# A change to a kernel

A Trainium2 kernel in Tile. Each change is traced through the code before it is run; then its result is given, and at the end why.

## The inputs

From the reference program:

~~~python
kernel_name = 'mk_cond_seq_d4_seqx_r8_4514a8'
~~~

The reference program's inputs, by name, type and shape:

~~~text
x: float32 [32, 128, 144]
cond_1152: float32 [32, 144]
L0_cond_w_mod: float32 [144, 864]
L0_cond_b_mod: float32 [864]
L0_cond_w_qkv: float32 [144, 432]
L0_cond_b_qkv: float32 [432]
L0_cond_g_q: float32 [9]
L0_cond_g_k: float32 [9]
L0_cond_w_proj: float32 [144, 144]
L0_cond_b_proj: float32 [144]
L0_cond_w1: float32 [144, 576]
L0_cond_b1: float32 [576]
L0_cond_w2: float32 [576, 144]
L0_cond_b2: float32 [144]
L1_cond_P: float32 [144, 64]
L1_cond_W: float32 [2016, 144]
L1_cond_b: float32 [2016]
L2_cond_W_qkv: float32 [144, 432]
L2_cond_b_qkv: float32 [432]
L2_cond_W_proj: float32 [144, 144]
L2_cond_b_proj: float32 [144]
L2_cond_W_fc1: float32 [144, 576]
L2_cond_b_fc1: float32 [576]
L2_cond_W_fc2: float32 [576, 144]
L2_cond_b_fc2: float32 [144]
L2_cond_W_ada: float32 [144, 864]
L2_cond_b_ada: float32 [864]
L3_cond_w_adaln: float32 [144, 864]
L3_cond_b_adaln: float32 [864]
L3_cond_w_qkv: float32 [144, 432]
L3_cond_b_qkv: float32 [432]
L3_cond_w_proj: float32 [144, 144]
L3_cond_b_proj: float32 [144]
L3_cond_w_gate: float32 [144, 4]
L3_cond_w1: float32 [4, 144, 576]
L3_cond_b1: float32 [4, 576]
L3_cond_w2: float32 [4, 576, 144]
L3_cond_b2: float32 [4, 144]
~~~

## The kernel

This version passes the check below. Parts that the changes do not touch are left out, as marked.

~~~python
from collections import defaultdict
from contextlib import ExitStack
import concourse.bass as bass
import concourse.tile as tile
from concourse import mybir
from concourse._compat import with_exitstack
F32 = mybir.dt.float32
U32 = mybir.dt.uint32
AF = mybir.ActivationFunctionType
ALU = mybir.AluOpType
AX = mybir.AxisListType
PSUM = bass.MemoryType.PSUM
DRAM = bass.MemoryType.DRAM
B, T, C = 32, 128, 144
KH = C // 2
CM, CR = 128, 16
NH, HD = 16, 9
FF = 4 * C
NFC = 5
D = 64
E = 4
G = 4
NG = B // G
EPS = 1e-6
SCALE = HD**-0.5
THETA = 2.0
# ... lines 27 to 33 stand in the diff
ROWS = (0, 2, 1, 3)
K_ID, K_MASK, K_SEL, K_TRI, K_SU, K_I2, K_LEV = 0, 128, 130, 138, 202, 346, 490
K_END = K_LEV + 6 * D
@with_exitstack
def tile_kernel(ctx: ExitStack, tc: tile.TileContext, a: dict, out: bass.AP):
    nc = tc.nc
    ctx.enter_context(tc.manual_schedule())
    const = ctx.enter_context(tc.tile_pool(name="const", bufs=1))
    small = ctx.enter_context(tc.tile_pool(name="small", bufs=4))
    work = ctx.enter_context(tc.tile_pool(name="work", bufs=2))
    dram = ctx.enter_context(tc.tile_pool(name="dram", bufs=1, space=DRAM))
    ps_s = ctx.enter_context(tc.tile_pool(name="ps_s", bufs=2, space=PSUM))
    ps_o = ctx.enter_context(tc.tile_pool(name="ps_o", bufs=1, space=PSUM))
    ps_m = ctx.enter_context(tc.tile_pool(name="ps_m", bufs=3, space=PSUM))
    def bank(shape, name):
        n = 1
        for s in shape[1:]:
            n *= s
        t = ps_m.tile([128, 512], F32, tag="m", name=name)
        v = t[: shape[0], :n]
        if len(shape) == 3:
            v = v.rearrange("p (a b) -> p a b", b=shape[2])
        elif len(shape) == 4:
            v = v.rearrange("p (a b c) -> p a b c", b=shape[2], c=shape[3])
        return v
    cst = const.tile([128, K_END], F32, name="cst")
    ident = cst[:, K_ID : K_ID + 128]
    rmask = cst[:, K_MASK : K_MASK + 2]
    sel = cst[:, K_SEL : K_SEL + 8]
    x_sb = const.tile([128, B, C], F32, name="x_sb")
    def load_x(g):
        nc.sync.dma_start(
            x_sb[:, g * G : (g + 1) * G, :],
            a["x"][g * G : (g + 1) * G].rearrange("b t c -> t b c"),
        )
    def load(pool, name, q=None):
        t = pool.tile(list(a[name].shape), F32, name=name)
# ... lines 71 to 73 left out
    pp = prep.enter_context(tc.tile_pool(name="prep", bufs=1))
    part = ExitStack()
    pm = part.enter_context(tc.tile_pool(name="prep_mod", bufs=1))
    cond = pp.tile([B, C], F32, name="cond")
# ... lines 78 to 83 left out
    gqk = const.tile([128, 2], F32, name="gqk")
    nc.scalar.dma_start(gqk, a["g"])
    w_mods = [load(pm, "L0_wmod")]
    load_x(0)
    class Block:
        pass
    def load_attn(pool, l, q=None):
        p = Block()
        for k in ("wqk", "wqkR", "wv", "wvR", "wproj"):
# ... lines 93 to 99 stand in the diff
    for l in ("L2", "L3"):
        w_mods.append(load(pm, f"{l}_wmod"))
    for g in range(1, NG):
        load_x(g)
    neghalf = const.tile([128, 8], F32, name="neghalf")
    nc.vector.memset(neghalf, -0.5)
    half = const.tile([128, 1], F32, name="half")
    nc.vector.memset(half, 0.5)
    before = const.tile([128, E, E], F32, name="before")
# ... lines 109 to 111 left out
        pattern=[[1, E], [-1, E]], channel_multiplier=0,
    )
    def ring(shape, name, n, fill):
        bufs = []
        for i in range(n):
            t = const.tile(shape, F32, name=f"{name}{i}")
            fill(t)
            bufs.append(t)
        state = {"i": 0}
        def take():
            state["i"] += 1
            return bufs[(state["i"] - 1) % n]
        return take
    def zeros(t):
        nc.gpsimd.memset(t, 0.0)
    def fill_v(t):
        nc.gpsimd.memset(t, 0.0)
        tv = t.rearrange("p (q r) s -> p q r s", r=2)
        for r in range(2):
            nc.gpsimd.memset(tv[:, :, r, r * SLOT + ONE : r * SLOT + ONE + 1], 1.0)
    def fill_qk(t):
# ... lines 133 to 143 stand in the diff
    csT = pp.tile([KH + 1, 2, B], F32, name="csT")
    pst = bank([KH + 1, 2, B], "ps_cs")
    for k in range(2):
        nc.tensor.transpose(pst[:, k, :], cs[:, k, :], ident[:B, :B])
    nc.vector.tensor_copy(csT, pst)
    gates = dram.tile([3, 2, B * C], F32, name="gates")
# ... lines 150 to 169 stand in the diff
        for c in range(2):
            for k in range(2):
                rows = slice(0, KH + k)
                nc.tensor.matmul(
                    psg[:, c, :], csT[rows, k, :], w[rows, k, MODC + c * C : MODC + (c + 1) * C],
                    start=k == 0, stop=k == 1,
                )
        gsb = pm.tile([B, 2 * C], F32, name=f"gsb{n}")
# ... lines 178 to 182 left out
    def load_gates(layer, g, n):
        t = work.tile([128, G, C], F32, tag=f"gates{n}", name=f"gates_{layer}_{g}_{n}")
        nc.sync.dma_start(
            t.rearrange("p b c -> p (b c)"),
            gates[layer, n, g * G * C : (g + 1) * G * C].partition_broadcast(128),
        )
        return t
    part.close()
# ... lines 191 to 204 stand in the diff
        u0 = pq.tile([128, D], F32, name="u0")
        ssa = pq.tile([128, D], F32, name="ssa")
        rca = pq.tile([128, D], F32, name="rca")
        tau = pq.tile([128, D], F32, name="tau")
        tri = cst[:, K_TRI : K_TRI + D]
        for j in range(D):
            n = C - j
            ps = bank([128, n + 1], f"ps_qr{j}")
            nc.tensor.matmul(
                ps, ident[:D, j : j + 1].to_broadcast([D, 128]), at[:D, j:], start=True, stop=True
            )
            row = small.tile([128, C + 1], F32, tag="qrr", name=f"qrr{j}", bufs=2)
# ... lines 217 to 220 left out
            junk = small.tile([128, C], F32, tag="qrj", name=f"qrj{j}", bufs=2)
            junk2 = small.tile([128, C], F32, tag="qrk", name=f"qrk{j}", bufs=2)
            first = row[:, 0:1].bitcast(U32)
            nc.scalar.activation(junk2[:, :n], ps[:, 1:], AF.Square, accum_out=ss)
            nc.vector.tensor_scalar(
                al.bitcast(U32), first, 0x7FFFFFFF, None, ALU.bitwise_and
            )
            nc.vector.tensor_scalar(
                sg.bitcast(U32), first, 0x80000000, 0x3F800000, ALU.bitwise_and, ALU.bitwise_or
# ... lines 230 to 247 left out
        idd = ident[:D, :D]
        v = pq.tile([D, C], F32, name="v")
        nc.vector.tensor_tensor(v, at[:D, :C], cst[:D, K_SU : K_SU + C], ALU.mult)
        dg = pq.tile([D, 2, D], F32, name="dg")
        nc.vector.tensor_tensor(dg[:, 0, :], u0[:D], idd, ALU.mult)
        nc.vector.tensor_tensor(dg[:, 1, :], tau[:D], idd, ALU.mult)
        nc.vector.tensor_tensor(v[:, :D], v[:, :D], dg[:, 0, :], ALU.add)
        tc_ = pq.tile([D, 1], F32, name="tauc")
        nc.vector.tensor_reduce(tc_, dg[:, 1, :], AX.X, ALU.add)
        ps = bank([KH, 2, D], "ps_vt")
        for k in range(2):
            nc.tensor.transpose(ps[:, k, :], v[:, k * KH : (k + 1) * KH], idd)
        vt = pq.tile([KH, 2, D], F32, name="vt")
        nc.scalar.copy(vt, ps)
        yield
        ps = bank([D, D], "ps_vv")
        for k in range(2):
            nc.tensor.matmul(ps, vt[:, k, :], vt[:, k, :], start=k == 0, stop=k == 1)
        ml = pq.tile([D, 6, D], F32, name="ml")
# ... lines 267 to 270 left out
        xs = pq.tile([D, 2, D], F32, name="xs")
        nc.vector.tensor_copy(xs[:, 0, :], idd)
        nc.vector.tensor_copy(xs[:, 1, :], idd)
        yield
        yt = pq.tile([D, D], F32, name="yt")
        for i in range(6):
            ps = bank([D, D], f"ps_yt{i}")
            nc.tensor.matmul(ps, ml[:, i, :], xs[:, 1, :], start=True, stop=True)
            nc.vector.tensor_copy(yt, ps)
            ps = bank([D, 2, D], f"ps_z{i}")
# ... lines 281 to 283 left out
            yield
        ps = bank([D, C], "ps_y")
        nc.tensor.matmul(ps, xs[:, 0, :], v, start=True, stop=True)
        y = pq.tile([D, C], F32, name="y")
        nc.vector.tensor_scalar(y, ps, tc_, None, ALU.mult)
        ps = bank([128, C], "ps_uT")
# ... lines 290 to 303 stand in the diff
        nc.gpsimd.memset(sgn, 1.0)
        nc.gpsimd.affine_select(
            out=sgn, in_=sgn, compare_op=ALU.is_ge, fill=-1.0, base=0,
            pattern=[[1, D]], channel_multiplier=-1,
        )
        def mat(name, tag=None):
            return pe.tile([128, NB2, D], F32, tag=tag or name, name=name)
        am = mat("am")
        i2b = cst[:, K_I2 : K_I2 + D].unsqueeze(1).to_broadcast([128, NB2, D])
        NI = 8
        for c in range(D // NI):
            wt = mat(f"wt{c}", ("pow3", "pow4", "even_lo", "odd_lo")[c % 4])[: KH + 1]
            wt = wt.rearrange("p (k i) d -> p k i d", k=2)
            nc.sync.dma_start(wt, a["W4"][:, :, c * NI : (c + 1) * NI, :])
            ps = bank([D, NI, B], f"ps_a{c}")
            for i in range(NI):
                for k in range(2):
                    rows = slice(0, KH + k)
                    nc.tensor.matmul(
                        ps[:, i, :], wt[rows, k, i, :], csT[rows, k, :], start=k == 0, stop=k == 1
                    )
            for h in range(2):
                nc.vector.tensor_tensor(
                    am[h * D : (h + 1) * D, :, c * NI : (c + 1) * NI].rearrange("p b i -> p i b"),
                    ps[:, :, h * NB2 : (h + 1) * NB2],
                    sgn[:, c * NI : (c + 1) * NI].unsqueeze(2).to_broadcast([D, NI, NB2]),
# ... lines 330 to 334 left out
        ps = bank([NB2, 2, D], "ps_norm")
        nc.tensor.transpose(ps.rearrange("b h d -> b (h d)"), rs_, ident)
# ... lines 337 to 344 left out
        nc.vector.tensor_tensor(
            vals[:, :, :NSQ], norm.unsqueeze(2).to_broadcast([NB2, 2, NSQ]), thr, ALU.is_gt
# ... lines 347 to 349 left out
        nc.vector.tensor_scalar_add(vals[:, :, NSQ : NSQ + 1], norm.unsqueeze(2), 1.0)
        ones = pe.tile([NB2, D], F32, name="ones")
        nc.gpsimd.memset(ones, 1.0)
        ps = bank([128, NB2, NSQ + 1], "ps_vals")
        for h in range(2):
            diag = pe.tile([NB2, NB2, NSQ + 1], F32, tag="diag", name=f"diag{h}")
            nc.vector.tensor_tensor(
                diag,
                vals[:, h, :].unsqueeze(1).to_broadcast([NB2, NB2, NSQ + 1]),
                ident[:NB2, :NB2].unsqueeze(2).to_broadcast([NB2, NB2, NSQ + 1]),
# ... lines 360 to 364 left out
        nc.vector.tensor_tensor(
            am, am, step[:, :, NSQ : NSQ + 1].to_broadcast([128, NB2, D]), ALU.mult
# ... lines 367 to 369 left out
        def product(ps, lhs, rhs, c):
            for b in range(NB4):
                for h in range(2):
                    rows = slice(h * D, (h + 1) * D)
                    nc.tensor.matmul(
                        ps[rows, b * D : (b + 1) * D],
                        lhs[rows, c * NB4 + b, :], rhs[rows, c * NB4 + b, :],
                        start=True, stop=True,
                    )
        def products(lhs, rhs, name, take):
            for c in range(2):
                ps = bank([128, 512], f"{name}_{c}")
                product(ps, lhs, rhs, c)
                take(
                    slice(c * NB4, (c + 1) * NB4), ps.rearrange("p (b d) -> p b d", d=D)
# ... lines 385 to 414 left out
        for t in range(NSQ):
            mask = step[:, :, t : t + 1].bitcast(U32).to_broadcast([128, NB2, D])
            for c in range(2):
                bs = slice(c * NB4, (c + 1) * NB4)
                pss = []
                for n, (x, y) in enumerate(((rotT, rot), (rot, rotT))):
                    ps = bank([128, 512], f"ps_sq{t}_{c}_{n}")
                    product(ps, x, y, c)
                    pss.append(ps.rearrange("p (b d) -> p b d", d=D))
                nc.vector.copy_predicated(rot[:, bs, :], mask[:, bs, :], pss[0])
                nc.vector.copy_predicated(rotT[:, bs, :], mask[:, bs, :], pss[1])
# ... lines 426 to 428 left out
    def prep_rot(rotT):
        for b in range(0, NB2, 2):
            ps = bank([128, 2, C], f"ps_ru{b}")
            for i in range(2):
                for h in range(2):
                    rows = slice(h * D, (h + 1) * D)
                    nc.tensor.matmul(
                        ps[rows, i, :], rotT[rows, b + i, :], uT[rows, :], start=True, stop=True
                    )
            nc.scalar.copy(rotU[:, b : b + 2, :], ps)
            yield
    PARAMS = {0: L0}
    st = defaultdict(dict)
    gr = defaultdict(dict)
    def of(s):
        layer, b = divmod(s, B)
# ... lines 445 to 452 stand in the diff
        nc.vector.bn_stats(bs, x_sb[:, b, :])
        nc.vector.bn_aggr(mv, bs)
        nc.gpsimd.tensor_scalar(rs[:, 0:1], mv[:, 1:2], 1.0, EPS, ALU.mult, ALU.add)
        nc.gpsimd.tensor_tensor(rs[:, 0:1], rs[:, 0:1], neghalf[:, :1], ALU.pow)
        nc.gpsimd.tensor_scalar(rs[:, 1:2], mv[:, 0:1], -1.0, 0.0, ALU.mult, ALU.add)
        xh = work.tile([128, CM], F32, tag="xh", name=f"xh_{kind}_{s}", bufs=4)
# ... lines 459 to 484 stand in the diff
        return slice(32 * i, 32 * i + 32)
    def project(g, kind, w, wR, ms, name):
        hM, hR = gr[g][f"hM_{kind}"], gr[g][f"hR_{kind}"]
        pss = [bank([128, G * T], f"{name}_{m}") for m in ms]
        for ps, m in zip(pss, ms):
            nc.tensor.matmul(ps, w[:, m : m + 128], hM, start=True, stop=False)
        for k, (ps, m) in enumerate(zip(pss, ms)):
            nc.tensor.matmul(
                ps, wR[rows4(k), m : m + 128], hR[rows4(k)], start=False, stop=True
            )
        return pss
    def by_token(g, kind, i0, n, w, wR, name):
        hM, hR = gr[g][f"hM_{kind}"], gr[g][f"hR_{kind}"]
# ... lines 498 to 504 stand in the diff
            name = f"{g[0]}_{g[1]}"
            gr[g]["qT"] = work.tile([128, 2, G * T], F32, tag="qT", name=f"qT_{name}")
            gr[g]["kT"] = work.tile([128, 4, G * T], F32, tag="kT", name=f"kT_{name}")
        return gr[g]["qT"], gr[g]["kT"]
    def qk_chunks(g, t):
        p = PARAMS[g[0]]
        qT, kT = qk_tiles(g)
        q, k = project(
            g, "a", p.wqk, p.wqkR, (t * 128, 256 + t * 128), f"ps_qk_{g[0]}_{g[1]}"
# ... lines 514 to 518 left out
    def qk0_project(s):
        layer, b, g, i = of(s)
        ps = by_token(g, "a", i, 1, L0.wqk, L0.wqkR, f"ps_qk_{s}")[:, 0, :]
        raw = work.tile(QS, F32, tag="qkraw", name=f"qkraw_{s}")
        sq = work.tile(QS, F32, tag="qksq", name=f"qksq_{s}", bufs=1)
        nc.scalar.copy(raw.rearrange("p s d -> p (s d)"), ps)
        nc.scalar.activation(sq.rearrange("p s d -> p (s d)"), ps, AF.Square, scale=1.0 / 3.0)
        st[s]["raw"], st[s]["sq"] = raw, sq
    def qk0_variance(s):
        va = small.tile([128, 32], F32, tag="qkv", name=f"qkv_{s}")
        nc.vector.tensor_reduce(va, st[s].pop("sq"), AX.X, ALU.add)
        nc.gpsimd.tensor_scalar(va, va, 1.0, EPS, ALU.mult, ALU.add)
        st[s]["va"] = va
    def qk0_power(s, n):
        va = st[s]["va"][:, 8 * n : 8 * n + 8]
        nc.gpsimd.tensor_tensor(va, va, neghalf, ALU.pow)
    def qk0_divide(s):
        qk = take_qk()
        nc.vector.tensor_tensor(
            qk[:, :, :HD], st[s].pop("raw"), st[s].pop("va").unsqueeze(2).to_broadcast(QS), ALU.mult
        )
        st[s]["qk"] = qk
    def qk0_T(s):
        layer, b, g, i = of(s)
        qT, kT = qk_tiles(g)
        qk = st[s].pop("qk")
        cols = slice(i * T, (i + 1) * T)
        ps = bank([128, 4, T], f"ps_qkT_{s}")
        for n in range(4):
            nc.tensor.transpose(
                ps[:, n, :], qk[:, 8 * n : 8 * n + 8, :].rearrange("p s d -> p (s d)"), ident
# ... lines 550 to 553 left out
    def values(g, i0):
        p = PARAMS[g[0]]
        ps = by_token(g, "a", i0, 2, p.wv, p.wvR, f"ps_v_{g[0]}_{g[1]}_{i0}")
        v = take_v()
        vv = v.rearrange("p (q r) s -> p q (r s)", r=2)
        src = ps.rearrange("p b (q r d) -> p (b q) r d", r=2, d=HD)
        nc.scalar.copy(vv[:, :, :HD], src[:, :, 0, :])
        nc.vector.tensor_copy(vv[:, :, 48 : 48 + HD], src[:, :, 1, :])
        for i in range(2):
            st[g[0] * B + g[1] * G + i0 + i]["v"] = v[:, i * NH : (i + 1) * NH, :]
    def largest(s):
        layer, b, g, i = of(s)
        cols = slice(i * T, (i + 1) * T)
        ps = bank([128, T], f"ps_nm_{s}")
        nc.tensor.transpose(ps, st[s].pop("nm"), ident)
        q2 = work.tile([128, 2, T], F32, tag="q2", name=f"q2_{s}")
        nc.vector.tensor_tensor(
            q2, gr[g]["qT"][:, :, cols], ps.unsqueeze(1).to_broadcast([128, 2, T]), ALU.add
        )
        st[s]["q2"] = q2
    def scores(s, w, n):
        mm = ([], [])
        if s is not None:
            layer, b, g, i = of(s)
            qT, kT = gr[g]["qT"], gr[g]["kT"].rearrange("p (r t) n -> p r t n", t=2)
            cols = slice(i * T, (i + 1) * T)
            ps = ps_s.tile([128, 2, 4 * T], F32, tag="s", name=f"ps_s_{s}_{n}")
            if n == 0:
                st[s]["nm"] = take_nm()
            for t in range(2):
                for e in range(2):
                    rows = rows4(2 * n + e)
                    o = ps[:, e, :].rearrange("p (r t k) -> p r t k", r=2, t=2)[:, :, t, :]
                    mm[0].append((o, qT[rows, t, cols], kT[rows, :, t, cols]))
        if w is not None:
            layer, b, g, i = of(w)
            kT, q2 = gr[g]["kT"], st[w]["q2"]
            cols = slice(i * T, (i + 1) * T)
            pw = ps_s.tile([128, 2, 4, T], F32, tag="s", name=f"ps_w_{w}_{n}")
            for k in range(4):
                for e in range(2):
                    rows = rows4(2 * (1 - n) + e)
                    mm[1].append((pw[:, e, k, :], kT[rows, k, cols], q2[rows, k % 2, :]))
        order = []
        for t in range(2):
            order += mm[0][2 * t : 2 * t + 2] + mm[1][4 * t : 4 * t + 4]
        for o, x, y in order:
            nc.tensor.matmul(o, x, y, start=True, stop=True)
        if s is not None:
            nmv = st[s]["nm"].rearrange("p (q s) -> p q s", s=SLOT)
            nc.vector.tensor_reduce(
                nmv[:, 4 * n : 4 * n + 4, ONE : ONE + 2],
                ps.rearrange("p j (r t k) -> p (j r) t k", r=2, t=2), AX.X, ALU.max, negate=True,
            )
        if w is not None:
            pr = work.tile([128, 8, T], F32, tag="pr", name=f"pr_{w}_{n}", bufs=4)
            nc.scalar.activation(pr, pw.rearrange("p j s q -> p (j s) q"), AF.Exp, scale=SCALE)
            st[w]["pr", 1 - n] = pr
    def weigh(s):
        ot = ps_o.tile([128, 512], F32, tag="o", name=f"ps_o_{s}")
        st[s]["ot"] = ot
        po = ot[:, : 2 * T].rearrange("p (t q) -> p t q", t=2)
        v, prs = st[s].pop("v"), [st[s].pop(("pr", n)) for n in range(2)]
        for t in range(2):
            for r in range(2):
                for j in ROWS:
                    nc.tensor.matmul(
                        po[rows4(j), t, :], v[:, 4 * j + 2 * t + r, :],
# ... lines 622 to 624 left out
        on = work.tile([128, 2, T], F32, tag="on", name=f"on_{s}")
        nc.scalar.copy(on, po)
        st[s]["on"] = on
    def sums(s):
        den = st[s]["ot"][:, 2 * T : 2 * T + 16].rearrange("p (t s) -> p t s", t=2)
        for t in range(2):
            nc.tensor.matmul(den[:, t, :], st[s]["on"][:, t, :], sel, start=True, stop=True)
        rd = small.tile([128, 2, 8], F32, tag="rd", name=f"rd_{s}")
        nc.vector.reciprocal(rd, den)
        rdx = work.tile([128, 2, 8, SLOT], F32, tag="rdx", name=f"rdx_{s}")
        nc.vector.tensor_copy(rdx, rd.unsqueeze(3).to_broadcast([128, 2, 8, SLOT]))
        st[s]["rdx"] = rdx
    def divide(s):
        po = st[s]["ot"][:, : 2 * T].rearrange("p (t q) -> p t q", t=2)
        rdx = st[s].pop("rdx")
        for t in range(2):
            nc.tensor.transpose(po[:, t, :], rdx[:, t, :, :].rearrange("p s c -> p (s c)"), ident)
        oT = work.tile([128, 2, T], F32, tag="oT", name=f"oT_{s}")
        nc.vector.tensor_tensor(oT, st[s].pop("on"), po, ALU.mult)
        st[s]["oT"] = oT
    def residual(b, ps, gate, name):
        t = work.tile([128, C], F32, tag="res", name=f"res_{name}", bufs=3)
        nc.vector.tensor_tensor(t, ps, gate, ALU.mult)
        nc.gpsimd.tensor_tensor(x_sb[:, b, :], x_sb[:, b, :], t, ALU.add)
    def project_out(s):
        layer, b, g, i = of(s)
        oT, w = st[s].pop("oT"), PARAMS[layer].wproj
        ps = bank([128, C], f"ps_pj_{s}")
# ... lines 653 to 705 stand in the diff
        rows = slice(0, D) if n < NG // 2 else slice(D, 128)
# ... lines 707 to 713 stand in the diff
            b = n * G + i
            ps = bank([128, C], f"ps_d_{b}")
            nc.tensor.matmul(ps, zT[rows, i, :], rotU[rows, b % NB2, :], start=True, stop=True)
            nc.vector.tensor_tensor(x_sb[:, b, :], x_sb[:, b, :], ps, ALU.add)
    def expert_weights(g):
        ps = by_token(g, "m", 0, G, L3.wgate, L3.wgateR, f"ps_g_{g[1]}")
        sh = [128, G, E]
        sh4 = [128, G, E, E]
        lg = small.tile(sh, F32, tag="lg", name=f"lg_{g[1]}", bufs=2)
        cw = small.tile(sh, F32, tag="cw", name=f"cw_{g[1]}", bufs=2)
        rank = small.tile(sh, F32, tag="rank", name=f"rank_{g[1]}", bufs=2)
        one = small.tile([128, G, 1], F32, tag="one", name=f"one_{g[1]}", bufs=2)
        gt = small.tile(sh4, F32, tag="gt", name=f"gt_{g[1]}", bufs=2)
        eq = small.tile(sh4, F32, tag="eq", name=f"eq_{g[1]}", bufs=2)
        nc.vector.tensor_copy(lg, ps)
        other = lg.unsqueeze(2).to_broadcast(sh4)
        own = lg.unsqueeze(3).to_broadcast(sh4)
        nc.vector.tensor_tensor(gt, other, own, ALU.is_gt)
        nc.vector.tensor_tensor(eq, other, own, ALU.is_equal)
        nc.vector.tensor_tensor(eq, eq, before.unsqueeze(1).to_broadcast(sh4), ALU.mult)
# ... lines 734 to 737 left out
        nc.vector.tensor_tensor(lg, lg, one.to_broadcast(sh), ALU.subtract)
        nc.scalar.activation(lg, lg, AF.Exp)
        nc.vector.tensor_tensor(cw, lg, rank, ALU.mult)
        nc.vector.tensor_reduce(one, cw, AX.X, ALU.add)
        nc.vector.reciprocal(one, one)
        nc.vector.tensor_tensor(cw, cw, one.to_broadcast(sh), ALU.mult)
# ... lines 744 to 753 stand in the diff
        w = gr[g]["cw"][:, i, e : e + 1]
        if e == 0:
            nc.vector.tensor_scalar(acc[:, i, :], ps, w, None, ALU.mult)
        else:
            nc.vector.scalar_tensor_tensor(acc[:, i, :], ps, w, acc[:, i, :], ALU.mult, ALU.add)
    def moe_out(g):
        acc, n = gr[g]["acc"], g[1]
        xg = x_sb[:, n * G : (n + 1) * G, :]
        nc.gpsimd.tensor_tensor(acc, acc, gr[g]["gm"], ALU.mult)
        nc.gpsimd.tensor_tensor(xg, xg, acc, ALU.add)
        nc.sync.dma_start(out[n * G : (n + 1) * G].rearrange("b t c -> t b c"), xg)
    late = L3 = None
    experts = []
    def load_late():
        nonlocal late, L3
        prep.close()
        late = ctx.enter_context(tc.tile_pool(name="late", bufs=1))
        q = nc.sync
        PARAMS[1] = L2 = load_attn(late, "L2", q)
        load_mlp(late, L2, "L2", q)
        PARAMS[2] = L3 = load_attn(late, "L3", q)
        for k in ("wgate", "wgateR"):
            setattr(L3, k, load(late, f"L3_{k}", q))
        for e in range(2):
            p = Block()
# ... lines 779 to 785 stand in the diff
        qr, ex = prep_qr(), prep_expm()
        rotT = None
        while qr or ex:
            if qr and next(qr, qr) is qr:
                qr = None
            if ex:
                said = next(ex, ex)
                if said is ex:
                    ex = None
                elif said is not None:
# ... lines 796 to 798 left out
    GAP = 3
    first = (0, B + GAP, 2 * B + GAP)
    at_tick = {first[l] + b: l * B + b for l in range(3) for b in range(B)}
    gaps = defaultdict(list)
    def put(tick, gap, f, *args):
        gaps[tick, gap].append((f, args))
    for layer in range(3):
        ahead = 8 if layer == 0 else 6
        for n in range(NG):
            g = (layer, n)
            t0 = first[layer] + n * G
            for i in range(G):
                s = layer * B + n * G + i
                if layer == 1 and i == 0:
# ... lines 813 to 819 stand in the diff
                    put(t0 + i - 3, "b", qk0_project, s)
                    put(t0 + i - 3, "c", qk0_variance, s)
                    put(t0 + i - 3, "c", qk0_power, s, 0)
                    put(t0 + i - 3, "d", qk0_power, s, 1)
                    put(t0 + i - 2, "a", qk0_power, s, 2)
# ... lines 825 to 846 stand in the diff
                put(t0 + 12, "b", moe_out, g)
    for e in (2, 3):
        put(first[3 - e] + B + 6, "c", lambda e=e: replace_mlp(PARAMS[3 - e], e))
    prep_gen = prepare()
    last_prep = first[1] - 9
    def fill(tick, gap):
        for f, args in gaps.pop((tick, gap), ()):
            f(*args)
        if gap in ("b", "c", "d")[tick < 0 :] and late is None:
            if next(prep_gen, 0) == 0:
                load_late()
            elif (tick, gap) == (last_prep, "d"):
                for _ in prep_gen:
                    pass
                load_late()
    for tick in range(-10, first[2] + B + 14):
        s0, s1, s2 = (at_tick.get(tick - k) for k in range(3))
        for layer in range(3):
            for n in range(NG):
                if tick == first[layer] + n * G:
# ... lines 867 to 887 stand in the diff
_ATTN = {
    "L0": ("L0_cond_w_qkv", "L0_cond_b_qkv", "L0_cond_w_proj", "L0_cond_b_proj"),
    "L2": ("L2_cond_W_qkv", "L2_cond_b_qkv", "L2_cond_W_proj", "L2_cond_b_proj"),
    "L3": ("L3_cond_w_qkv", "L3_cond_b_qkv", "L3_cond_w_proj", "L3_cond_b_proj"),
}
_MOD = {
    "L0": ("L0_cond_w_mod", "L0_cond_b_mod"),
# ... lines 895 to 897 left out
def constants():
    import numpy as np
    p = np.arange(128)
    c = np.zeros((128, K_END), np.float32)
# ... lines 902 to 904 left out
    c[np.arange(8) * SLOT + ONE, K_SEL + np.arange(8)] = 1.0
    j = np.arange(D)
    c[:, K_TRI : K_TRI + D] = -1.0 * ((p % D)[:, None] > j[None, :])
    c[:, K_SU : K_SU + C] = (p % D)[:, None] < np.arange(C)[None, :]
    c[p, K_I2 + p % D] = 1.0
    for level in range(6):
        n = 1 << level
        rows, cols = np.arange(D)[:, None] // n, j[None, :] // n
        c[:D, K_LEV + level * D : K_LEV + (level + 1) * D] = (rows % 2 == 0) & (cols == rows + 1)
    return c
def kernel(**inputs):
    import numpy as np
    import concourse.bacc as bacc
    from concourse.bass_utils import run_bass_kernel_spmd
    inputs = {k: np.asarray(v) for k, v in inputs.items()}
    arrays = {"x": inputs["x"], "cond": inputs["cond_1152"]}
    arrays["PT"] = np.ascontiguousarray(inputs["L1_cond_P"].T)
    arrays["consts"] = constants()
    h = np.arange(NH)
    hj, ht, hr = h // 4, h // 2 % 2, h % 2
    d = np.arange(HD)
    def halves(w, b):
        out = np.zeros((KH + 1, 2, w.shape[1]), w.dtype)
# ... lines 928 to 939 stand in the diff
        if name == "L0":
            to = (HD * (8 * ht + 2 * hj + hr)[:, None] + d).ravel()
            n = C
        else:
            to = ((128 * ht + 32 * hj + SLOT * hr)[:, None] + d).ravel()
            n = 256
        wqk, bqk = np.zeros((C, 2 * n), w.dtype), np.zeros(2 * n, w.dtype)
        for i in range(2):
            wqk[:, i * n + to] = w[:, i * C + src]
# ... lines 949 to 966 stand in the diff
        mlp(f"L3_{e}", *(inputs[f"L3_cond_{k}"][e] for k in ("w1", "b1", "w2", "b2")))
    w = inputs["L3_cond_w_gate"]
    main_and_rest("L3_wgate", w, np.zeros(E, w.dtype))
    for name, (wn, bn) in _MOD.items():
# ... lines 971 to 984 stand in the diff
        arrays[f"{name}_wmod"] = halves(wm, bm)
    g = np.zeros((128, 2), inputs["L0_cond_g_q"].dtype)
    for i, k in enumerate(("L0_cond_g_q", "L0_cond_g_k")):
        g.reshape(8, SLOT, 2)[:, :HD, i] = inputs[k]
    arrays["g"] = g
    W, bias = inputs["L1_cond_W"], inputs["L1_cond_b"]
    iu, ju = np.triu_indices(D, k=1)
    w4 = np.zeros((KH + 1, 2, D, D), W.dtype)
    cols = W.T.reshape(2, KH, -1).transpose(1, 0, 2)
    for i, j in ((iu, ju), (ju, iu)):
        w4[:KH, :, i, j] = cols
        w4[KH, 1, i, j] = bias
    arrays["W4"] = w4
    nc = bacc.Bacc("TRN2", target_bir_lowering=False, num_devices=1)
    feeds, aps = {}, {}
    for k, v in arrays.items():
        v = np.ascontiguousarray(v)
        feeds[f"in_{k}"] = v
        aps[k] = nc.dram_tensor(f"in_{k}", v.shape, mybir.dt.from_np(v.dtype), kind="ExternalInput").ap()
    out = nc.dram_tensor("out_x", (B, T, C), F32, kind="ExternalOutput").ap()
# ... lines 1005 to 1008 left out
~~~

## The check

Each version is built for the chip and then run in the instruction-level simulator with its race detector on. The run must end, and the outputs must be finite and agree with the reference within bounds. A version can fail by a data race, a semaphore race, a deadlock, NaN or inf, wrong values, a read of memory that it has not written, or a refusal by the build. The simulator fills memory that was never written with NaN and refuses most reads of bytes that still belong to an earlier tile. Tile gives a tile its slot at its first write; tiles of one tag take their slots in the order in which the code first writes them, while other ready work may be reordered; a deadlock over slots is found when the kernel is built. The race detector takes semaphore waits and drains, with what follows from them, as order. Queue order serves between TensorE's matmuls and transposes, except in the row-tile case below; on another engine it does not order a compute instruction's write after an earlier compute instruction's read, whatever the distance. It also counts as data races, when nothing orders them, two engines on one PSUM bank and 32-partition quadrant, reads included; two matmuls from different row tiles of one tiling mode into one bank and quadrant; and two Pool instructions in which different Q7 cores both read or both write the same 16 partitions, the cores being counted from each operand's start partition. A wait on an engine's compute instruction covers its earlier compute instructions. Most reads of SBUF or PSUM bytes last written under another tensor's name are refused, padding included.

## Change 1, to the kernel above

~~~diff
--- before.py
+++ after.py
@@ -27,7 +27,7 @@
 NSQ = 18
 NB2 = B // 2
 SH_A, SH_M, SC_A, SC_M = range(4)
-MODC = 4 * (CM + 64)
+MODC = 4 * (CM + 32)
 SLOT = 16
 ONE = HD
 TINY = 1e-18
@@ -93,7 +93,7 @@
             setattr(p, k, load(pool, f"{l}_{k}", q))
         return p
     def load_mlp(pool, p, l, q=None):
-        for k in ("w1", "w1R", "w2", "b2"):
+        for k in ("w1", "w1R", "w2"):
             setattr(p, k, load(pool, f"{l}_{k}", q))
     L0 = load_attn(const, "L0")
     load_mlp(const, L0, "L0")
@@ -133,11 +133,14 @@
         nc.gpsimd.memset(t, 0.0)
         for i in range(2):
             nc.gpsimd.memset(t[:, 16 + 8 * i : 24 + 8 * i, ONE + i : ONE + i + 1], 1.0)
-    take_xr = ring([128, G, 64], "xr", 4, zeros)
+    def fill_h(t):
+        nc.gpsimd.memset(t[:, 4], 0.0)
+        nc.gpsimd.memset(t[64:65, 4], 1.0)
+    take_xr = ring([128, 128], "xr", 8, zeros)
     take_nm = ring([128, 128], "nm", 2, zeros)
     take_qk = ring([128, 32, SLOT], "qkn", 2, fill_qk)
     take_v = ring([128, 2 * NH, 32], "vaug", 2, fill_v)
-    take_h = ring([128, NFC, G, T], "hid", 1, lambda t: None)
+    take_h = ring([128, NFC, G, T], "hid", 1, fill_h)
     cs = pp.tile([B, 2, KH + 1], F32, name="cs")
     nc.vector.memset(cs[:, :, KH : KH + 1], 1.0)
     nc.scalar.activation(cs[:, :, :KH], cond.rearrange("b (k p) -> b k p", p=KH), AF.Silu)
@@ -150,20 +153,22 @@
     modM, modR = [], []
     for n, w in enumerate(w_mods):
         mm = const.tile([128, 4, B], F32, name=f"modM{n}")
-        mr = const.tile([64, 4, B], F32, name=f"modR{n}")
+        mr = const.tile([128, 4, B], F32, name=f"modR{n}")
         ps = bank([128, 8, B], f"ps_mod{n}")
         for c in range(8):
-            m, at0 = (CM, (c % 4) * 192) if c < 4 else (64, (c % 4) * 192 + CM)
+            at0 = (c % 4) * (CM + 32)
             for k in range(2):
                 rows = slice(0, KH + k)
-                nc.tensor.matmul(
-                    ps[:m, c, :], w[rows, k, at0 : at0 + m], csT[rows, k, :],
-                    start=k == 0, stop=k == 1,
-                )
+                if c < 4:
+                    wc = w[rows, k, at0 : at0 + CM]
+                else:
+                    wc = w[rows, k, at0 + CM : at0 + CM + 32]
+                    wc = wc.unsqueeze(1).to_broadcast([KH + k, 4, 32])
+                nc.tensor.matmul(ps[:, c, :], wc, csT[rows, k, :], start=k == 0, stop=k == 1)
         nc.vector.tensor_copy(mm[:, :2, :], ps[:, :2, :])
         nc.vector.tensor_scalar_add(mm[:, 2:, :], ps[:, 2:4, :], 1.0)
-        nc.vector.tensor_copy(mr[:, :2, :], ps[:64, 4:6, :])
-        nc.vector.tensor_scalar_add(mr[:, 2:, :], ps[:64, 6:8, :], 1.0)
+        nc.vector.tensor_copy(mr[:, :2, :], ps[:, 4:6, :])
+        nc.vector.tensor_scalar_add(mr[:, 2:, :], ps[:, 6:8, :], 1.0)
         modM.append(mm)
         modR.append(mr)
         psg = bank([B, 2, C], f"ps_gate{n}")
@@ -191,14 +196,14 @@
     g2 = const.tile([128, 1], F32, name="g2")
     nc.vector.tensor_scalar(g2, gqk[:, 0:1], gqk[:, 1:2], None, ALU.mult)
     wm = pp.tile([128, 32], F32, name="wm")
-    for w, n in ((L0.wqk, 128), (L0.wqkR, 64)):
+    for w, n in ((L0.wqk, 128), (L0.wqkR, 128)):
         wh = w.rearrange("p (s d) -> p s d", d=HD)
         nc.vector.tensor_reduce(wm[:n], wh, AX.X, ALU.add)
         nc.vector.tensor_scalar(wm[:n], wm[:n], 1.0 / HD, None, ALU.mult)
         nc.vector.tensor_tensor(wh, wh, wm[:n].unsqueeze(2).to_broadcast([n, 32, HD]), ALU.subtract)
     uT = const.tile([128, C], F32, name="uT")
     uM = const.tile([128, D], F32, name="uM")
-    uR = const.tile([32, D], F32, name="uR")
+    uR = const.tile([128, D], F32, name="uR")
     rotU = const.tile([128, NB2, C], F32, name="rotU")
     def prep_qr():
         pq = prep.enter_context(tc.tile_pool(name="prep_qr", bufs=1))
@@ -290,14 +295,14 @@
         for h in range(2):
             nc.tensor.matmul(ps[h * D : (h + 1) * D], v[:, :D], y, start=True, stop=True)
         nc.vector.tensor_tensor(uT, cst[:, K_I2 : K_I2 + C], ps, ALU.subtract)
-        ur = pq.tile([D, 32], F32, name="ur")
+        ur = pq.tile([D, 128], F32, name="ur")
         nc.vector.memset(ur, 0.0)
         nc.vector.tensor_copy(ur[:, :CR], uT[:D, CM:])
         ps = bank([128, 2, D], "ps_u")
         nc.tensor.transpose(ps[:, 0, :], uT[:D, :CM], idd)
-        nc.tensor.transpose(ps[:32, 1, :], ur, idd)
+        nc.tensor.transpose(ps[:, 1, :], ur, idd)
         nc.vector.tensor_copy(uM, ps[:, 0, :])
-        nc.vector.tensor_copy(uR, ps[:32, 1, :])
+        nc.vector.tensor_copy(uR, ps[:, 1, :])
     def prep_expm():
         pe = prep.enter_context(tc.tile_pool(name="prep_expm", bufs=1))
         sgn = pe.tile([D, D], F32, name="sgn")
@@ -445,8 +450,6 @@
         return layer, b, (layer, b // G), b % G
     def ln_stats(s, kind):
         layer, b, g, i = of(s)
-        if i == 0:
-            gr[g][f"xr_{kind}"] = take_xr()
         bs = small.tile([128, 6], F32, tag="st", name=f"st_{kind}_{s}")
         mv = small.tile([128, 2], F32, tag="mv", name=f"mv_{kind}_{s}")
         rs = small.tile([128, 2], F32, tag="rs", name=f"rs_{kind}_{s}")
@@ -459,26 +462,27 @@
         nc.gpsimd.tensor_scalar(
             xh, x_sb[:, b, :CM], rs[:, 1:2], rs[:, 0:1], ALU.add, ALU.mult
         )
+        xr = take_xr()
         nc.gpsimd.tensor_scalar(
-            gr[g][f"xr_{kind}"].rearrange("p i (k c) -> p i k c", k=2)[:, i, :, :CR],
-            x_sb[:, b, CM:].unsqueeze(1).to_broadcast([128, 2, CR]),
+            xr.rearrange("p (k c) -> p k c", k=4)[:, :, :CR],
+            x_sb[:, b, CM:].unsqueeze(1).to_broadcast([128, 4, CR]),
             rs[:, 1:2], rs[:, 0:1], ALU.add, ALU.mult,
         )
-        st[s][f"xh_{kind}"] = xh
+        st[s][f"xh_{kind}"], st[s][f"xr_{kind}"] = xh, xr
     def ln_T(s, kind):
         layer, b, g, i = of(s)
         if i == 0:
-            for k, n in (("hM", 128), ("hR", 64)):
+            for k in ("hM", "hR"):
                 gr[g][f"{k}_{kind}"] = work.tile(
-                    [n, G, T], F32, tag=f"{k}_{kind}", name=f"{k}_{kind}_{s}"
+                    [128, G, T], F32, tag=f"{k}_{kind}", name=f"{k}_{kind}_{s}"
                 )
         sh, sc = (SH_A, SC_A) if kind == "a" else (SH_M, SC_M)
         ps = bank([128, 2, T], f"ps_hT_{kind}_{s}")
         nc.tensor.transpose(ps[:, 0, :], st[s].pop(f"xh_{kind}"), ident)
-        nc.tensor.transpose(ps[:64, 1, :], gr[g][f"xr_{kind}"][:, i, :], ident)
-        for k, m, n in (("hM", modM[layer], 128), ("hR", modR[layer], 64)):
+        nc.tensor.transpose(ps[:, 1, :], st[s].pop(f"xr_{kind}"), ident)
+        for k, m in (("hM", modM[layer]), ("hR", modR[layer])):
             nc.scalar.activation(
-                gr[g][f"{k}_{kind}"][:, i, :], ps[:n, k == "hR", :], AF.Identity,
+                gr[g][f"{k}_{kind}"][:, i, :], ps[:, k == "hR", :], AF.Identity,
                 bias=m[:, sh, b : b + 1], scale=m[:, sc, b : b + 1],
             )
     def rows4(i):
@@ -498,7 +502,7 @@
         ps = bank([128, n, w.shape[1]], name)
         for i in range(n):
             nc.tensor.matmul(ps[:, i, :], hM[:, i0 + i, :], w, start=True, stop=False)
-            nc.tensor.matmul(ps[:, i, :], hR[rows4(0), i0 + i, :], wR[rows4(0), :], start=False, stop=True)
+            nc.tensor.matmul(ps[:, i, :], hR[:, i0 + i, :], wR, start=False, stop=True)
         return ps
     def qk_tiles(g):
         if "qT" not in gr[g]:
@@ -653,53 +657,44 @@
         for t in range(2):
             nc.tensor.matmul(ps, oT[:, t, :], w[:, t, :], start=t == 0, stop=t == 1)
         residual(b, ps, gr[g]["ga"][:, i, :], f"a_{s}")
-    def fc1(g, p, name):
-        hid = take_h()
-        for m in range(0, 4, 2):
-            pss = project(g, "m", p.w1, p.w1R, (m * 128, m * 128 + 128), f"ps_h_{name}")
-            for k, ps in enumerate(pss):
-                nc.scalar.activation(hid[:, m + k], ps.rearrange("p (i t) -> p i t", t=T), AF.Gelu_apprx_tanh)
-        hM, hR = gr[g]["hM_m"], gr[g]["hR_m"]
-        ps = bank([128, 2, T], f"ps_h_{name}_512")
-        for h in range(2):
-            nc.tensor.matmul(
-                ps[64 * h : 64 * h + 64], p.w1[:, 512:], hM[:, 2 * h : 2 * h + 2, :],
-                start=True, stop=False,
-            )
-        for h in range(2):
-            nc.tensor.matmul(
-                ps[64 * h : 64 * h + 64], p.w1R[rows4(h), 512:], hR[rows4(h), 2 * h : 2 * h + 2, :],
-                start=False, stop=True,
-            )
-        nc.scalar.activation(hid[:, 4, :2, :], ps, AF.Gelu_apprx_tanh)
-        gr[g]["hid"] = hid
+    def fc1(g, p, name, part):
+        if "hid" not in gr[g] or gr[g]["hid"][0] != name:
+            gr[g]["hid"] = name, take_h()
+        hid = gr[g]["hid"][1]
+        if part < 2:
+            ms = (2 * part, 2 * part + 1)
+            pss = project(g, "m", p.w1, p.w1R, [m * 128 for m in ms], f"ps_h_{name}")
+            for m, ps in zip(ms, pss):
+                nc.scalar.activation(hid[:, m], ps.rearrange("p (i t) -> p i t", t=T), AF.Gelu_apprx_tanh)
+            return
+        ps = bank([128, G, T], f"ps_h_{name}_512")
+        nc.tensor.matmul(ps, p.w1[:, 512:], gr[g]["hM_m"], start=True, stop=False)
+        nc.tensor.matmul(ps, p.w1R[:, 512:], gr[g]["hR_m"], start=False, stop=True)
+        nc.scalar.activation(hid[:64, 4], ps[:64], AF.Gelu_apprx_tanh)
     def fc2(g, p, i, name):
-        hid = gr[g]["hid"]
+        hid = gr[g]["hid"][1]
         ps = bank([128, C], f"ps_f_{name}")
-        nc.tensor.matmul(ps, gr[g]["hR_m"][rows4(0), i, :], p.b2, start=True, stop=False)
-        for m in range(4):
-            nc.tensor.matmul(ps, hid[:, m, i, :], p.w2[:, m, :], start=False, stop=False)
-        rows = slice(64 * (i // 2), 64 * (i // 2) + 64)
-        nc.tensor.matmul(ps, hid[rows, 4, i % 2, :], p.w2[rows, 4, :], start=False, stop=True)
+        for m in range(NFC):
+            nc.tensor.matmul(ps, hid[:, m, i, :], p.w2[:, m, :], start=m == 0, stop=m == NFC - 1)
         return ps
-    def mlp1(g):
-        fc1(g, PARAMS[g[0]], f"{g[0]}_{g[1]}")
+    def mlp1(g, part):
+        fc1(g, PARAMS[g[0]], f"{g[0]}_{g[1]}", part)
     def mlp2(g, i):
         b = g[1] * G + i
         ps = fc2(g, PARAMS[g[0]], i, f"{g[0]}_{b}")
         residual(b, ps, gr[g]["gm"][:, i, :], f"m_{g[0]}_{b}")
     def rotate_T(n):
-        xr = take_xr()
-        nc.gpsimd.tensor_copy(xr[:, :, :CR], x_sb[:, n * G : (n + 1) * G, CM:])
         xM = work.tile([128, G, T], F32, tag="xM", name=f"xM_{n}", bufs=1)
-        xR = work.tile([32, G, T], F32, tag="xR", name=f"xR_{n}", bufs=1)
+        xR = work.tile([128, G, T], F32, tag="xR", name=f"xR_{n}", bufs=1)
         ps = bank([128, G, T], f"ps_xT_{n}")
         for i in range(G):
             nc.tensor.transpose(ps[:, i, :], x_sb[:, n * G + i, :CM], ident)
         nc.scalar.copy(xM, ps)
-        ps = bank([32, G, T], f"ps_xR_{n}")
+        ps = bank([128, G, T], f"ps_xR_{n}")
         for i in range(G):
-            nc.tensor.transpose(ps[:, i, :], xr[:, i, :32], ident)
+            xr = take_xr()
+            nc.gpsimd.tensor_copy(xr[:, :CR], x_sb[:, n * G + i, CM:])
+            nc.tensor.transpose(ps[:, i, :], xr, ident)
         nc.scalar.copy(xR, ps)
         gr["rot", n] = xM, xR
     def rotate(n):
@@ -707,7 +702,7 @@
         xM, xR = gr.pop(("rot", n))
         ps = bank([128, G, T], f"ps_z_{n}")
         nc.tensor.matmul(ps[rows], uM, xM, start=True, stop=False)
-        nc.tensor.matmul(ps[rows], uR[:32], xR, start=False, stop=True)
+        nc.tensor.matmul(ps[rows], uR, xR, start=False, stop=True)
         zT = work.tile([128, 8, T], F32, tag="pr", name=f"zT_{n}", bufs=4)[:, :G, :]
         nc.scalar.copy(zT[rows], ps[rows])
         for i in range(G):
@@ -744,10 +739,10 @@
         gr[g]["cw"] = cw
     def expert(e):
         return experts[(0, 1, 3, 2)[e]]
-    def moe1(g, e):
-        if e == 0:
+    def moe1(g, e, part):
+        if "acc" not in gr[g]:
             gr[g]["acc"] = late.tile([128, G, C], F32, tag="acc", name=f"acc_{g[1]}")
-        fc1(g, expert(e), f"3_{g[1]}_{e}")
+        fc1(g, expert(e), f"3_{g[1]}_{e}", part)
     def moe2(g, e, i):
         acc = gr[g]["acc"]
         ps = fc2(g, expert(e), i, f"3_{g[1]}_{e}_{i}")
@@ -779,7 +774,7 @@
             load_mlp(late, p, f"L3_{e}", q)
             experts.append(p)
     def replace_mlp(p, e):
-        for k in ("w1", "w1R", "w2", "b2"):
+        for k in ("w1", "w1R", "w2"):
             nc.sync.dma_start(getattr(p, k), a[f"L3_{e}_{k}"])
         experts.append(p)
     def prepare():
@@ -813,7 +808,7 @@
                     put(t0 - ahead - 2, "c", rotate_T, n)
                     put(t0 - ahead - 1, "b", rotate, n)
                 put(t0 + i - ahead, "stats", ln_stats, s, "a")
-                put(t0 + i - ahead + 1, "b", ln_T, s, "a")
+                put(t0 + i - ahead + 1, "a", ln_T, s, "a")
                 put(t0 + i + 3, "stats", ln_stats, s, "m")
                 put(t0 + i + 4, "a", ln_T, s, "m")
                 if layer == 0:
@@ -825,22 +820,28 @@
                     put(t0 + i - 2, "b", qk0_power, s, 3)
                     put(t0 + i - 2, "d", qk0_divide, s)
                     put(t0 + i - 1, "c", qk0_T, s)
-            if layer:
-                put(t0 - 2, "d", qk_chunks, g, 0)
-                put(t0 - 1, "c", qk_chunks, g, 1)
             put(t0, "b", values, g, 0)
             put(t0 + 1, "b", values, g, 2)
             if layer < 2:
-                put(t0 + 8, "c", mlp1, g)
-                put(t0 + 8, "d", mlp2, g, 0)
-                put(t0 + 9, "b", mlp2, g, 1)
-                put(t0 + 9, "c", mlp2, g, 2)
-                put(t0 + 10, "b", mlp2, g, 3)
+                if layer:
+                    put(t0 - 2, "c", qk_chunks, g, 0)
+                    put(t0 - 1, "c", qk_chunks, g, 1)
+                put(t0 + 8, "c", mlp1, g, 0)
+                put(t0 + 8, "d", mlp1, g, 2)
+                put(t0 + 9, "c", mlp1, g, 1)
+                put(t0 + 9, "d", mlp2, g, 0)
+                put(t0 + 10, "b", mlp2, g, 1)
+                put(t0 + 10, "d", mlp2, g, 2)
+                put(t0 + 11, "b", mlp2, g, 3)
             else:
+                put(t0 - 2, "d", qk_chunks, g, 0)
+                put(t0 - 1, "d", qk_chunks, g, 1)
                 put(t0 + 7, "d", expert_weights, g)
                 for e in range(E):
-                    put(t0 + 8 + e, "c", moe1, g, e)
-                    put(t0 + 8 + e, "d", moe2, g, e, 0)
+                    put(t0 + 8 + e, "c", moe1, g, e, 2)
+                    put(t0 + 8 + e, "c", moe1, g, e, 0)
+                    put(t0 + 8 + e, "d", moe1, g, e, 1)
+                    put(t0 + 9 + e, "a", moe2, g, e, 0)
                     put(t0 + 9 + e, "a", moe2, g, e, 1)
                     put(t0 + 9 + e, "b", moe2, g, e, 2)
                     put(t0 + 9 + e, "b", moe2, g, e, 3)
@@ -867,21 +868,21 @@
                     gr[layer, n]["ga"] = load_gates(layer, n, 0)
                 if tick == first[layer] + n * G + 6:
                     gr[layer, n]["gm"] = load_gates(layer, n, 1)
-        if s1 is not None:
-            largest(s1)
         fill(tick, "a")
         scores(s0, s1, 0)
         fill(tick, "stats")
         if s2 is not None:
             weigh(s2)
         fill(tick, "b")
-        scores(s0, s1, 1)
         if s2 is not None:
             sums(s2)
+        scores(s0, s1, 1)
         fill(tick, "c")
         if s2 is not None:
             divide(s2)
         fill(tick, "d")
+        if s0 is not None:
+            largest(s0)
         if s2 is not None:
             project_out(s2)
     assert not gaps, sorted(gaps)
@@ -928,12 +929,13 @@
         out[:KH] = w.reshape(2, KH, -1).transpose(1, 0, 2)
         out[KH, 1] = b
         return out
-    def main_and_rest(name, w, b):
+    def main_and_rest(name, w, b, twice=0):
         arrays[name] = np.ascontiguousarray(w[:CM])
-        rest = np.zeros((2, 32, w.shape[1]), w.dtype)
-        rest[:, :CR] = w[CM:]
-        rest[:, CR] = b
-        arrays[f"{name}R"] = rest.reshape(64, -1)
+        rest = np.zeros((4, 32, w.shape[1]), w.dtype)
+        rest[0, :CR] = w[CM:]
+        rest[0, CR] = b
+        rest[1, :, :twice] = rest[0, :, :twice]
+        arrays[f"{name}R"] = rest.reshape(128, -1)
     for name, (wqkv, bqkv, wproj, bproj) in _ATTN.items():
         w, b = inputs[wqkv], inputs[bqkv]
         src = (HD * h[:, None] + d).ravel()
@@ -949,18 +951,19 @@
             bqk[i * n + to] = b[i * C + src]
         if name != "L0":
             bqk[n + 128 * ht + 32 * hj + SLOT * hr + ONE + ht] = 1.0
-        main_and_rest(f"{name}_wqk", wqk, bqk)
+        main_and_rest(f"{name}_wqk", wqk, bqk, 0 if name == "L0" else 2 * n)
         main_and_rest(f"{name}_wv", w[:, 2 * C :], b[2 * C :])
         wp = np.zeros((128, 2, C), w.dtype)
         wp[((32 * hj + SLOT * hr)[:, None] + d).ravel(), np.repeat(ht, HD)] = inputs[wproj][src]
         wp[ONE, 0] = inputs[bproj]
         arrays[f"{name}_wproj"] = wp
     def mlp(name, w1, b1, w2, b2):
-        main_and_rest(f"{name}_w1", w1, b1)
-        w2 = np.concatenate([w2, w2[512:]])
+        pad = np.zeros((C + 1, 64), w1.dtype)
+        main_and_rest(
+            f"{name}_w1", np.hstack([w1, pad[:C]]), np.hstack([b1, pad[C]]), CM * (NFC - 1)
+        )
+        w2 = np.vstack([w2, b2, pad[:63, :1].repeat(C, 1)])
         arrays[f"{name}_w2"] = np.ascontiguousarray(w2.reshape(NFC, 128, C).transpose(1, 0, 2))
-        arrays[f"{name}_b2"] = np.zeros((32, C), w2.dtype)
-        arrays[f"{name}_b2"][CR] = b2
     mlp("L0", *(inputs[f"L0_cond_{k}"] for k in ("w1", "b1", "w2", "b2")))
     mlp("L2", *(inputs[f"L2_cond_{k}"] for k in ("W_fc1", "b_fc1", "W_fc2", "b_fc2")))
     for e in range(E):
@@ -971,14 +974,12 @@
         w, b = inputs[wn], inputs[bn]
         wm, bm = np.zeros((C, MODC + 2 * C), w.dtype), np.zeros(MODC + 2 * C, w.dtype)
         for i, chunk in enumerate((0, 3, 1, 4)):
-            to, src = i * (CM + 64), slice(chunk * C, (chunk + 1) * C)
+            to, src = i * (CM + 32), slice(chunk * C, (chunk + 1) * C)
             wm[:, to : to + C], bm[to : to + C] = w[:, src], b[src]
             if i < 2:
                 bm[to + C] = 1.0
             else:
                 bm[to + C : to + CM + 32] = -1.0
-            for t in (wm.T, bm):
-                t[to + CM + 32 : to + CM + 64] = t[to + CM : to + CM + 32]
         for i, chunk in enumerate((2, 5)):
             to, src = MODC + i * C, slice(chunk * C, (chunk + 1) * C)
             wm[:, to : to + C], bm[to : to + C] = w[:, src], b[src]
~~~

### Trace

1. The diff, hunk by hunk.
- `MODC` becomes 4*160 = 640; `load_mlp` drops `b2`.
- `fill_h` is new on the `hid` ring; the `xr` ring becomes eight [128,128] buffers.
- `modR` grows to 128 partitions, with a stationary operand broadcast four times.
- The rows of `wm` used for `L0.wqkR`, and `uR` and `ur`, widen to 128.
- `ln_stats` and `ln_T` use one `xr` per sample and 128-row `hR`.
- `by_token` contracts all of `hR`.
- `fc1` takes a `part`; `fc2` uses five full chunks; `rotate_T` and `rotate` use 128 rows.
- `moe1` takes a part; `replace_mlp` drops `b2`.
- `ln_T` "a" moves from gap "b" to gap "a"; `qk_chunks`, `mlp1`, `mlp2`, `moe1`, `moe2` get new ticks or gaps.
- `largest` moves to the end of the tick; `sums` goes before `scores(.., 1)`.
- The host packing of `R` weights, `w1`, `w2` and `wmod` follows.

2. Modulation. Chunk c starts at c*160; its rest block is columns 128 to 159, copied to four 32-row groups by `to_broadcast([KH + k, 4, 32])`. The stationary operand has 4*32 = 128 columns, and `ps[:, c, :]` is 128 x 32. Host: `bm[to + C] = 1.0` sits at offset 144, row 16 of each group. For scale, `-1.0` over 144 to 159 plus 1.0 gives 0. So row 16 of `hR` is 1 and rows 17 to 31 are 0 in every group. The values are right. Whether the builder takes a 3-D stationary operand is not shown; the Trainium skill does say an engine operand carries later dims as steps along the partition, so the encoding has room for a step of 0.

3. Rest weights. `rest[0]` holds the weights and bias, `rest[1, :, :twice]` a copy. `project` reads `wR[rows4(k)]` for k = 0, 1, needing both groups; L2/L3 `wqk` has twice = 512, and `w1` has twice = 512 for columns 0 to 511. `by_token` sums all four groups and is used with L0 `wqk`, `wv`, `wgate`, all twice = 0, so the rest counts once. `fc1` part 2 sums all groups on columns 512 to 639, where group 1 is zero. No double count.

4. Hidden layer. `w1` is 576 + 64 = 640 wide. `w2` is 576 + 1 + 63 = 640 rows, so `b2` is chunk 4, row 64. `fill_h` sets that row to 1 and rows 65 to 127 to 0; the activation writes only `hid[:64, 4]`. Every row that `fc2` reads is written, and `b2` enters once.

5. Does `fill_h` race on Pool? `nc.gpsimd.memset(t[:, 4], 0.0)` starts at partition 0; `nc.gpsimd.memset(t[64:65, 4], 1.0)` starts at 64. Counted from the start partition, core 4 and core 0 write partition 64. The skill's GPSIMD page says consecutive Pool instructions are no barrier between cores. The two writes overlap in bytes, so Tile sees a WAW dependency and owns the semaphores; whether it emits a wait on Pool's own tick is not printed. It stays a possible race, not a certain one.

6. `xr` ring. `ln_stats` takes one at gap "stats"; `ln_T` reads it one tick later in "a". Between them come at most the other kind's buffer and `rotate_T`'s four, under eight. `rotate_T` writes only columns 0 to 15, so columns 32 to 47 and the like may hold older values. They were zeroed or written earlier, so they are finite, and `ur` is zero beyond `CR`, making `uR` rows 16 to 127 zero. The product is unharmed.

7. `hM_a` has two slots. With ahead = 8, group n+2 first writes at t0+1, gap "a" (t0+8-8+1), while `values(g, 2)` still reads group n at t0+1, gap "b". Does it deadlock? The ScalarE write waits for that matmul. TensorE before it needs `scores(.., 0)`, `weigh` of products made in the previous tick, and one `ps_m` bank. `ln_T` "m" of group n-1 is put earlier, so its activation is not behind the blocked one; `ln_T` "a" holds one bank of three. The matmuls do not need the blocked activation, so TensorE reaches `values` and the slot frees. This costs a stall, with no cycle seen.

8. `largest(s0)` at the end of the tick follows both `scores` calls that fill `nm`; q2 is read next tick as s1. `sums` needs only `on`, from `weigh`. Both moves keep their producers first.

9. The single `hid` buffer. Layers 0 and 1: `mlp1` at t0+8 "c", "d" and t0+9 "c"; `mlp2` at t0+9 "d", t0+10 "b", t0+10 "d", t0+11 "b"; the next group begins at t0+12 "c". Layer 2: `moe2` of expert e ends at t0+9+e "b", and the next `moe1` is at t0+9+e "c". `hM_m` is overwritten two groups later, at t0+12 "a", after t0+11. No overwrite here.

10. Do the MLP weights live as long as the later `mlp2`? The unchanged line is `put(first[3 - e] + B + 6, "c", lambda e=e: replace_mlp(PARAMS[3 - e], e))`. For e = 3 it fires at tick 0 + 32 + 6 = 38, gap "c", on `PARAMS[0] = L0`, and sends expert 3's `w1`, `w1R`, `w2` by DMA into L0's tiles.
- First group: t0 = 0, last `mlp2` at tick 11. Middle, n = 4: t0 = 16, last at 27. Both precede 38.
- Last group, n = 7: t0 = 28. Before the change its last `mlp2` was `put(t0 + 10, "b", mlp2, g, 3)`, tick 38 "b", just ahead of 38 "c".
- After the change: `mlp2` 0 at 37 "d", 1 at 38 "b", 2 at `t0 + 10, "d"` = 38 "d", 3 at `t0 + 11, "b"` = 39 "b".
`fill` runs "b", then "c", then "d", so the replacing DMA is issued in code before `mlp2` 2 and 3.

11. What does Tile do with that order? It sees a write of `L0.w2` followed by reads and makes the reads wait for the DMA. Nothing races; the reads get expert 3's `w2`, whose chunk 4 row 64 is also expert 3's `b2`. Samples 30 and 31 of layer 0 then add `hid` times the wrong matrix, gated, to `x_sb`. All values are finite.

12. Layer 1 repeats it. e = 2 fires at first[1] + 38 = 73 "c" on `PARAMS[1]`; group 7 has t0 = 35 + 28 = 63, so `mlp2` 2 runs at 73 "d" and 3 at 74 "b", with expert 2's `w2`. `w1` and `w1R` were last read at 72 "c", so they are safe.

13. Space: `w1` and `w1R` each grow 256 bytes per MLP, `b2` saves 576, `wmod` shrinks, and the `xr` ring stays 4096 bytes. No refusal there.

14. Ranking. The early weight replacement is fixed by the Python schedule and holds on every run; it spoils samples 30 and 31 twice without any race or NaN. The Pool memset pair and the broadcast stationary operand are only possible earlier stops. The forecast is finite wrong values.

Verdict before the run: it gives wrong values (chance of passing: 5 in 100).

### Result

The version was refused by the build.

~~~text
AssertionError: matmul: the stationary operand (lhsT) lowers to [[1856, 72], [0, 4], [1, 32]], which must be a [K, M] pattern with exactly one free dimension (got 3 dims including the partition dim); slice or rearrange lhsT so its free dims merge (the compiler back end: "RHS AP can only have one free dimension")
  line 1007, in kernel: tile_kernel(tc, aps, out)
  line 167, in tile_kernel: nc.tensor.matmul(ps[:, c, :], wc, csT[rows, k, :], start=k == 0, stop=k == 1)
~~~

## Trying a fix

The message names the stationary operand `wc` of line 167. Its pattern [[1856, 72], [0, 4], [1, 32]] is one partition dim, 2 * (640 + 288) = 1856 elements a row and 72 = KH partitions at k = 0, followed by the `to_broadcast` step of 0 and the 32 columns. Those free dims cannot merge, and only one is allowed. Step 2 left this open. The change's `wc.unsqueeze(1)` set it off at c = 4. A repair must fill all four 32-partition groups from a plain slice: four matmuls into `ps` at partitions 0, 32, 64 and 96 need no wider `wmod` and no copy. No other printed stationary operand broadcasts inside its columns this way. Steps 10 and 12 name a second fault, also mended: `replace_mlp` must follow the last `mlp2`, at 39 "b" and 74 "b".

~~~diff
--- before.py
+++ after.py
@@ -157,13 +157,12 @@
         ps = bank([128, 8, B], f"ps_mod{n}")
         for c in range(8):
-            at0 = (c % 4) * (CM + 32)
-            for k in range(2):
-                rows = slice(0, KH + k)
-                if c < 4:
-                    wc = w[rows, k, at0 : at0 + CM]
-                else:
-                    wc = w[rows, k, at0 + CM : at0 + CM + 32]
-                    wc = wc.unsqueeze(1).to_broadcast([KH + k, 4, 32])
-                nc.tensor.matmul(ps[:, c, :], wc, csT[rows, k, :], start=k == 0, stop=k == 1)
+            m, at0 = (CM, c * (CM + 32)) if c < 4 else (32, (c - 4) * (CM + 32) + CM)
+            for p0 in range(0, 128, m):
+                for k in range(2):
+                    rows = slice(0, KH + k)
+                    nc.tensor.matmul(
+                        ps[p0 : p0 + m, c, :], w[rows, k, at0 : at0 + m], csT[rows, k, :],
+                        start=k == 0, stop=k == 1,
+                    )
         nc.vector.tensor_copy(mm[:, :2, :], ps[:, :2, :])
         nc.vector.tensor_scalar_add(mm[:, 2:, :], ps[:, 2:4, :], 1.0)
@@ -848,5 +847,5 @@
                 put(t0 + 12, "b", moe_out, g)
     for e in (2, 3):
-        put(first[3 - e] + B + 6, "c", lambda e=e: replace_mlp(PARAMS[3 - e], e))
+        put(first[3 - e] + B + 7, "c", lambda e=e: replace_mlp(PARAMS[3 - e], e))
     prep_gen = prepare()
     last_prep = first[1] - 9
~~~

Each stationary slice now has one free dim. Every group closes before the next opens in its quadrant, all from one row tile, and `weigh` already writes 32-partition outputs. Replacement moves to 39 "c" and 74 "c", after the last `mlp2`; experts 2 and 3 are first needed at 77 and 78. No memory is added. Left open are the Pool memset pair of step 5 and the early `ln_T` slot of step 7; a pass is the likelier outcome. Chance of passing: 66 in 100.

The patched version passed the check.

The pass confirms that the build takes the plain 32-column slices and that the values agree with the reference; the patched version was not run on a chip. The patch cures the refusal and keeps the four copies. It gives up one matmul per chunk and `k` for four where c >= 4, and starts each weight replacement one tick later. No run tested the move to `B + 7` alone, so its need rests on the count of ticks.

## Why change 1 failed

The deciding rule is in the message: lhsT must be a [K, M] pattern with exactly one free dimension. The product 4 * 32 = 128 fits the array, but that is not the test. Two free dims like these merge only if the outer step equals the inner step times the inner count, here 32.

Before the change every operand of this loop was a plain slice, `w[rows, k, at0 : at0 + m]`. The host had written the 32 rest columns twice, so no broadcast was needed.

The second fault has its own rule. Tile keeps a write and the other accesses to the same bytes of a tile in the order of the code, so an `mlp2` issued after the replacing DMA waits for it and reads the new weights. Before the change the last `mlp2` of the layer's last group stood at `t0 + 10, "b"`, one gap ahead of the replacement.

On a chip. The build refuses this version, so no program exists and nothing reaches a chip.

The trace in hindsight. Step 2 stopped short. It had the operand in hand and rightly said that the builder's answer was not shown, but then leaned on "the encoding has room for a step of 0". That is the general operand format; the limit on lhsT is narrower, so the remark gave no ground for acceptance. A zero step by itself was not the issue: the passing code uses `ident[:D, j : j + 1].to_broadcast([D, 128])` as lhsT, with a zero step in a single free dim. Step 14 then ranked the operand as only a possible stop, although a refusal comes before any value.

Steps 10 to 12 recount correctly, but the wrong values that they predict were not run: the build stopped first, and the patched version has the replacement after the last `mlp2`.

Step 5's memset pair and step 7's wait for a slot drew no complaint in the patched version.

To carry over. When a change replicates a matmul's stationary operand by broadcasting, write out its [step, count] list and check that the free dims merge into one. A single zero-step dim passed here, but [0, 4] over [1, 32] did not.
